# A change to a kernel

A Trainium2 kernel in raw Bass. Each change is traced through the code before it is run; then its result is given, and at the end why.

## The inputs

From the reference program:

~~~python
kernel_name = 'mk_rec_standalone_d1_rec_r8_619559'
_drawn_inputs = setup_inputs
def setup_inputs(seed: int=0):
    np.random.seed(seed)
    _w = jnp.asarray
    def _rec_inputs():
        import jax
        import jax.numpy as jnp
        _rk = jax.random.key(seed)
        r_x = -0.00154741 + 1.00114 * jax.random.normal(jax.random.fold_in(_rk, 1), (512, 64), jnp.float32)
        return r_x
    r_x = _rec_inputs()
    def _L0_rec_setup():
        import jax, jax.numpy as jnp
        import numpy as np
        import itertools
        LN_EPS = 1e-05
        def _combo_idx(d):
            pairs = np.array(list(itertools.combinations(range(d), 2)), dtype=np.int32)
            trips = np.array(list(itertools.combinations(range(d), 3)), dtype=np.int32)
            return (pairs, trips)
        key = jax.random.key(seed)
        k1, k2 = jax.random.split(key)
        d, batch, out_dim = (64, 512, 512)
        total = d + d * (d - 1) // 2 + d * (d - 1) * (d - 2) // 6
        x = jax.random.normal(k1, (batch, d), dtype=jnp.float32)
        W = jax.random.normal(k2, (total, out_dim), dtype=jnp.float32) * (1.0 / np.sqrt(total))
        b = jnp.zeros((out_dim,), dtype=jnp.float32)
        gamma = jnp.ones((out_dim,), dtype=jnp.float32)
        beta = jnp.zeros((out_dim,), dtype=jnp.float32)
        return {'x': x, 'W': W, 'b': b, 'gamma': gamma, 'beta': beta}
    _L0_rec_all = _L0_rec_setup()
    _L0_rec_in = {k: v for k, v in _L0_rec_all.items() if k in ('W', 'b', 'gamma', 'beta')}
    del _L0_rec_all
    return {'r_x': r_x, 'L0_rec_W': _L0_rec_in['W'], 'L0_rec_b': _L0_rec_in['b'], 'L0_rec_gamma': _L0_rec_in['gamma'], 'L0_rec_beta': _L0_rec_in['beta']}
def setup_inputs(seed=0):
    import zlib
    import numpy as np
    out = dict(_drawn_inputs(seed))
    spreads = {'L0_rec_b': (0.0, 0.1), 'L0_rec_gamma': (1.0, 0.2), 'L0_rec_beta': (0.0, 0.1)}
    factors = {}
    for name, (base, spread) in spreads.items():
        noise = np.random.default_rng([zlib.crc32(name.encode()), seed]).standard_normal(out[name].shape)
        drawn = base * np.exp(spread * noise) if base else spread * noise
        out[name] = jnp.asarray(drawn.astype(out[name].dtype))
    for name, factor in factors.items():
        out[name] = (out[name] * factor).astype(out[name].dtype)
    return out
~~~

## The kernel

This version passes the check below.

~~~python
from contextlib import ExitStack
import concourse.bass as bass
from concourse import mybir
F32 = mybir.dt.float32
F32R = mybir.dt.float32r
ALU = mybir.AluOpType
ACT = mybir.ActivationFunctionType
EPS = 1e-5
D, BATCH, OUT = 64, 512, 512
P = 128
BT = BATCH // P
PAIRS = D * (D - 1) // 2
TRIPLES = D * (D - 1) * (D - 2) // 6
TOTAL = D + PAIRS + TRIPLES
PT = -(-PAIRS // P)
LEAD = PT * P - PAIRS
def n_pairs(i):
    return (D - 1 - i) * (D - 2 - i) // 2
def first_pair(i):
    return PAIRS - (D - i) * (D - 1 - i) // 2
def first_triple(i):
    return TOTAL - (D - i) * (D - 1 - i) * (D - 2 - i) // 6
MIN_TILES = 2
GROUPS = sum(n_pairs(i) >= MIN_TILES * P for i in range(D))
SEGMENTS = []
_tiles = 0
for _n in range(MIN_TILES, PT):
    _gs = [g for g in range(GROUPS) if n_pairs(GROUPS - 1 - g) // P == _n]
    SEGMENTS.append((_n, _gs[0], len(_gs), _tiles))
    _tiles += _n * len(_gs)
PAIR_TILE0 = _tiles
PACK_TILE0 = PAIR_TILE0 + PT
RUNS = [(0, D - LEAD, 0, None, None)]
_row = D - LEAD
for _i in range(D - 2):
    _rows = n_pairs(_i) % P if _i < GROUPS else n_pairs(_i)
    if _rows:
        RUNS.append((_row, _rows, first_triple(_i), _i, LEAD + first_pair(_i + 1)))
        _row += _rows
PACKED = _row
PACKS = -(-PACKED // P)
LAST_ROWS = PACKED - (PACKS - 1) * P
def pieces(tile):
    out = []
    for at, rows, w, x, p in RUNS:
        lo, hi = max(at, tile * P), min(at + rows, (tile + 1) * P)
        if lo < hi:
            out.append((lo - tile * P, hi - lo, w + lo - at, x, None if p is None else p + lo - at))
    return out
def pair_runs(tile):
    out = []
    for j in range(D - 1):
        at = LEAD + first_pair(j)
        lo, hi = max(at, tile * P), min(at + D - 1 - j, (tile + 1) * P)
        if lo < hi:
            out.append((lo - tile * P, hi - lo, j, j + 1 + lo - at))
    return out
RING = 8
GATHER = 4
FSLOTS = 8
SELECTED = MIN_TILES
PACK_BATCH = PT
BATCHES = -(-PACKS // PACK_BATCH)
LAST = 5
def feature_at(tile):
    return tile + RING if tile < FSLOTS else PT + tile
def selections():
    import numpy as np
    sel = np.zeros((D, SELECTED * 2 * P), np.float32)
    for f in range(SELECTED):
        for p0, rows, j, k in pair_runs(PT - 1 - f):
            for r in range(rows):
                sel[j, f * 2 * P + p0 + r] = 1.0
                sel[k + r, f * 2 * P + P + p0 + r] = 1.0
    return sel
def build(nc, x, x_t, sel, w, b, gamma, beta, out):
    ctx = ExitStack()
    with ctx:
        def sb(name, shape, dt=F32):
            return ctx.enter_context(nc.sbuf_tensor(name, shape, dt))
        def sem(name):
            return ctx.enter_context(nc.semaphore(name))
        p_hi = sb("p_hi", [P, PT, BATCH], F32R)
        p_lo = sb("p_lo", [P, PT, BATCH], F32R)
        w_raw = sb("w_raw", [P, 2, PT, OUT])
        w_hi = sb("w_hi", [P, RING, OUT], F32R)
        w_lo = sb("w_lo", [P, RING, OUT], F32R)
        left = sb("left", [P, GATHER, BATCH])
        right = sb("right", [P, GATHER, BATCH])
        prod = sb("prod", [P, GATHER, BATCH])
        acc = sb("acc", [P, BT, OUT])
        x_col = sb("x_col", [P, BT, D])
        b_all = sb("b_all", [P, OUT])
        gamma_all = sb("gamma_all", [P, OUT])
        beta_all = sb("beta_all", [P, OUT])
        stats = sb("stats", [P, BT, 6])
        mean_var = sb("mean_var", [P, BT, 2])
        small = sb("small", [P, BT, 6])
        psum = ctx.enter_context(nc.psum_tensor("psum", [P, 2 * BT, OUT], F32))
        p_list = nc.dram_tensor("p_list", (PT * P, BATCH), F32, kind="Internal").ap()
        consts_in = sem("consts_in")
        start_in = [sem("start_in_x"), sem("start_in_sel")]
        selected = sem("selected")
        factor_copied = sem("factor_copied")
        gathered = [sem(f"gathered{s}") for s in range(GATHER)]
        packed_gathered = [sem(f"packed_gathered{s}") for s in range(GATHER)]
        norm_in = sem("norm_in")
        ones_set = sem("ones_set")
        prod_ready = sem("prod_ready")
        p_stored = sem("p_stored")
        feat_hi = sem("feat_hi")
        p_ready = sem("p_ready")
        f_ready = sem("f_ready")
        w_landed = sem("w_landed")
        pack_landed = [sem(f"pack_landed{s}") for s in range(BATCHES)]
        hi_ready = sem("hi_ready")
        lo_ready = sem("lo_ready")
        w_used = sem("w_used")
        drained = sem("drained")
        all_summed = [sem(f"all_summed{m}") for m in range(BT)]
        ln_step = sem("ln_step")
        veps_ready = sem("veps_ready")
        root_ready = sem("root_ready")
        normed = sem("normed")
        relu_done = sem("relu_done")
        stored = sem("stored")
        block = ctx.enter_context(nc.Block())
        def gather_dmas(f):
            s = f % GATHER
            first, second = [], []
            if f < PT:
                tile = PT - 1 - f
                if tile == 0:
                    first.append((left[0:LEAD, s, :], x_t[D - LEAD:D, :]))
                for p0, rows, j, k in pair_runs(tile):
                    first.append((left[p0:p0 + rows, s, :], x_t[j:j + 1, :].to_broadcast([rows, BATCH])))
                    second.append((right[p0:p0 + rows, s, :], x_t[k:k + rows, :]))
                return first, second
            for p0, rows, _, i, q in pieces(f - PT):
                if i is None:
                    first.append((left[p0:p0 + rows, s, :], x_t[0:rows, :]))
                else:
                    first.append((left[p0:p0 + rows, s, :], x_t[i:i + 1, :].to_broadcast([rows, BATCH])))
                    second.append((right[p0:p0 + rows, s, :], p_list[q:q + rows, :]))
            return first, second
        GATHER_DONE = [None] * SELECTED
        for f in range(SELECTED, PT + PACKS):
            signal = (gathered if f < PT else packed_gathered)[f % GATHER]
            earlier = max([v for s, v in GATHER_DONE[SELECTED:] if s is signal], default=0)
            GATHER_DONE.append((signal, earlier + 16 * sum(map(len, gather_dmas(f)))))
        ONES = {PT - 1: 1, PT: 2}
        def row_of_full(g, n):
            a = g + (D - GROUPS)
            return TOTAL - a * (a - 1) * (a - 2) // 6 - n * P
        def result(m):
            return (right, prod)[m // 2][:, m % 2, :]
        @block.sync
        def _(sp):
            def load(row, n, buf):
                src = w[bass.ds(row, n * P), :].rearrange("(t p) o -> p t o", p=P)
                sp.dma_start(w_raw[:, buf, 0:n, :], src).then_inc(w_landed, 16)
            sp.dma_start(left[0:D, SELECTED, :], x_t).then_inc(start_in[0], 16)
            before = []
            for n, g0, count, k0 in SEGMENTS:
                before += [k0 + n * c for c in range(count)]
            for n, g0, count, k0 in SEGMENTS:
                peel = 2 if g0 == 0 else 1
                for g in range(g0, g0 + peel):
                    if g >= 1:
                        sp.wait_ge(w_landed, 16 * g)
                    if g >= 2:
                        sp.wait_ge(lo_ready, before[g - 1])
                    load(row_of_full(g, n), n, g % 2)
                if count > peel:
                    with sp.Fori(g0 + peel, g0 + count) as g:
                        sp.wait_ge(w_landed, g * 16)
                        sp.wait_ge(lo_ready, (g - (g0 + 1)) * n + k0)
                        load(row_of_full(g, n), n, g % 2)
            sp.wait_ge(w_landed, 16 * GROUPS)
            sp.wait_ge(lo_ready, before[GROUPS - 1])
            sp.dma_start(w_raw[:, GROUPS % 2, :, :], w[D - LEAD:D - LEAD + PT * P, :].rearrange("(t p) o -> p t o", p=P)).then_inc(w_landed, 16)
            sp.wait_ge(p_stored, 16 * PT)
            for f in range(PT, PT + PACKS):
                sp.wait_ge(prod_ready, f - GATHER + 1)
                for dst, src in gather_dmas(f)[1]:
                    sp.dma_start(dst, src).then_inc(GATHER_DONE[f][0], 16)
            for m in range(BT):
                sp.wait_ge(relu_done, m + 1)
                sp.dma_start(out[m * P:(m + 1) * P, :], result(m)).then_inc(stored, 16)
            sp.wait_ge(stored, 16 * BT)
        @block.gpsimd
        def _(pool):
            def ones(f, value):
                nc.gpsimd.memset(right[0:(LEAD if f < PT else D - LEAD), f % GATHER, :], 1.0).then_inc(ones_set, 1)
            def gather(f):
                if f == SELECTED:
                    pool.wait_ge(selected, SELECTED)
                if f >= GATHER:
                    pool.wait_ge(prod_ready, f - GATHER + 1)
                if f in ONES:
                    ones(f, 1.0)
                for dst, src in sum(gather_dmas(f), []) if f < PT else []:
                    pool.dma_start(dst, src).then_inc(GATHER_DONE[f][0], 16)
            def store(f):
                tile = PT - 1 - f
                pool.wait_ge(prod_ready, f + 1)
                if f:
                    pool.wait_ge(p_stored, 16 * f)
                pool.dma_start(p_list[tile * P:(tile + 1) * P, :], prod[:, f % GATHER, :]).then_inc(p_stored, 16)
            for f in range(SELECTED, PT):
                gather(f)
                store(f - 2)
            pool.dma_start(gamma_all[:], gamma.to_broadcast([P, OUT])).then_inc(norm_in, 16)
            pool.dma_start(beta_all[:], beta.to_broadcast([P, OUT])).then_inc(norm_in, 16)
            for f in range(PT - 2, PT):
                store(f)
            gather(PT)
            for batch in range(BATCHES):
                pool.wait_ge(lo_ready, PAIR_TILE0 + PT * batch)
                for tile in range(PACK_BATCH * batch, min(PACKS, PACK_BATCH * (batch + 1))):
                    for p0, rows, row, _, _ in pieces(tile):
                        pool.dma_start(w_raw[p0:p0 + rows, (GROUPS + 1 + batch) % 2, tile % PACK_BATCH, :],
                                     w[row:row + rows, :]).then_inc(pack_landed[batch], 16)
        @block.scalar
        def _(act):
            def split_hi(raw, k, rows=P):
                act.wait_ge(w_used, k + 1)
                nc.scalar.copy(w_hi[0:rows, k % RING, :], raw).then_inc(hi_ready, 1)
            act.dma_start(right[0:D, SELECTED, 0:SELECTED * 2 * P], sel).then_inc(start_in[1], 16)
            act.dma_start(x_col[:], x.rearrange("(m p) d -> p m d", p=P)).then_inc(consts_in, 16)
            act.dma_start(b_all[:], b.to_broadcast([P, OUT])).then_inc(consts_in, 16)
            def hi_of_group(g, n, g0, k0):
                act.wait_ge(w_landed, g * 16 + 16)
                for t in range(n):
                    split_hi(w_raw[:, g % 2, n - 1 - t, :], (g - g0) * n + (k0 + t))
            hi_of_group(0, *SEGMENTS[0][:2], 0)
            for f in range(SELECTED):
                act.wait_ge(selected, f + 1)
                nc.scalar.copy(right[:, f, :], psum[:, BT + 2 * f + 1, :]).then_inc(factor_copied, 1)
            for n, g0, count, k0 in SEGMENTS:
                peel = 1 if g0 == 0 else 0
                with act.Fori(g0 + peel, g0 + count) as g:
                    hi_of_group(g, n, g0, k0)
            act.wait_ge(w_landed, 16 * (GROUPS + 1))
            def gather_left(f):
                act.wait_ge(prod_ready, f - GATHER + 1)
                for dst, src in gather_dmas(f)[0]:
                    act.dma_start(dst, src).then_inc(GATHER_DONE[f][0], 16)
            def gather_lefts(at):
                for j in range(PACKS):
                    if at == (0 if j < GATHER else feature_at(j - GATHER) + 1):
                        gather_left(PT + j)
            for t in range(PT):
                split_hi(w_raw[:, GROUPS % 2, t, :], PAIR_TILE0 + t)
                gather_lefts(t)
            for batch in range(BATCHES):
                tiles = range(PACK_BATCH * batch, min(PACKS, PACK_BATCH * (batch + 1)))
                act.wait_ge(pack_landed[batch], 16 * sum(len(pieces(t)) for t in tiles))
                for tile in tiles:
                    rows = P if tile < PACKS - 1 else LAST_ROWS
                    split_hi(w_raw[0:rows, (GROUPS + 1 + batch) % 2, tile % PACK_BATCH, :], PACK_TILE0 + tile, rows)
                    gather_lefts(PT + tile)
            for m in range(BT):
                act.wait_ge(veps_ready, m + 1)
                nc.scalar.activation(small[:, m, 1:2], small[:, m, 0:1], ACT.Sqrt).then_inc(root_ready, 1)
                act.wait_ge(normed, m + 1)
                o = result(m)
                nc.scalar.activation(o, o, ACT.Relu).then_inc(relu_done, 1)
        @block.vector
        def _(dve):
            dve.sem_inc(drained, 2 * BT)
            steps = [0]
            def after(ins):
                steps[0] += 1
                ins.then_inc(ln_step, 1)
                dve.wait_ge(ln_step, steps[0])
            def split_lo(raw, k, rows=P):
                dve.wait_ge(hi_ready, k + 1)
                nc.vector.tensor_tensor(w_lo[0:rows, k % RING, :], raw, w_hi[0:rows, k % RING, :].bitcast(F32),
                                        ALU.subtract).then_inc(lo_ready, 1)
            def multiply(f, rows=P):
                s = f % GATHER
                if f >= SELECTED:
                    dve.wait_ge(*GATHER_DONE[f])
                else:
                    dve.wait_ge(factor_copied, f + 1)
                if f in ONES:
                    dve.wait_ge(ones_set, ONES[f])
                if GATHER <= f < PT + GATHER:
                    dve.wait_ge(p_stored, 16 * (f - GATHER + 1))
                if f >= GATHER:
                    dve.wait_ge(prod_ready, f - GATHER + 1)
                nc.vector.tensor_tensor(prod[0:rows, s, :], left[0:rows, s, :] if f >= SELECTED else psum[:, BT + 2 * f, :], right[0:rows, s, :], ALU.mult).then_inc(prod_ready, 1)
                dve.wait_ge(prod_ready, f + 1)
            def split(f, hi, lo, ready, rows=P):
                s = f % GATHER
                nc.vector.tensor_copy(hi, prod[0:rows, s, :]).then_inc(feat_hi, 1)
                dve.wait_ge(feat_hi, f + 1)
                nc.vector.tensor_tensor(lo, prod[0:rows, s, :], hi.bitcast(F32), ALU.subtract).then_inc(ready, 1)
            def build_p(f):
                tile = PT - 1 - f
                multiply(f)
                split(f, p_hi[:, tile, :], p_lo[:, tile, :], p_ready)
            def drain(g, tiles, first=False):
                dve.wait_ge(w_used, tiles + RING)
                for m in range(BT):
                    if not first:
                        dve.wait_ge(drained, g * BT + (BT + m + 1))
                    nc.vector.scalar_tensor_tensor(
                        out=acc[:, m, :], in0=psum[:, (g % 2) * BT + m, :], scalar=x_col[:, m, bass.ds((GROUPS - 1) - g, 1)],
                        in1=b_all[:] if first else acc[:, m, :], op0=ALU.mult, op1=ALU.add).then_inc(drained, 1)
            def lo_of_group(g, n, g0, k0):
                for t in range(n):
                    split_lo(w_raw[:, g % 2, n - 1 - t, :], (g - g0) * n + (k0 + t))
            lo_of_group(0, *SEGMENTS[0][:2], 0)
            for f in range(SELECTED):
                build_p(f)
            for n, g0, count, k0 in SEGMENTS:
                peel = 2 if g0 == 0 else 0
                if peel:
                    lo_of_group(1, n, g0, k0)
                    dve.wait_ge(consts_in, 32)
                    drain(0, n, first=True)
                with dve.Fori(g0 + peel, g0 + count) as g:
                    lo_of_group(g, n, g0, k0)
                    drain(g - 1, (g - g0) * n + k0)
                build_p(n)
            def packed_lo(tile):
                rows = P if tile < PACKS - 1 else LAST_ROWS
                split_lo(w_raw[0:rows, (GROUPS + 1 + tile // PACK_BATCH) % 2, tile % PACK_BATCH, :], PACK_TILE0 + tile, rows)
            def packed_feature(tile):
                rows = P if tile < PACKS - 1 else LAST_ROWS
                f, s = PT + tile, tile % FSLOTS
                multiply(f, rows)
                dve.wait_ge(w_used, RING + (PAIR_TILE0 if tile < FSLOTS else PACK_TILE0 - FSLOTS) + tile + 1)
                split(f, p_hi[0:rows, s, :], p_lo[0:rows, s, :], f_ready, rows)
            for t in range(PT):
                split_lo(w_raw[:, GROUPS % 2, t, :], PAIR_TILE0 + t)
                if t == 0:
                    drain(GROUPS - 1, PAIR_TILE0)
                for tile in range(FSLOTS):
                    if feature_at(tile) == t:
                        packed_feature(tile)
            for tile in range(PACKS):
                packed_lo(tile)
                if tile >= FSLOTS:
                    packed_feature(tile)
            dve.wait_ge(norm_in, 32)
            dve.wait_ge(prod_ready, PT + PACKS)
            for m in range(BT):
                dve.wait_ge(all_summed[m], 1)
                h = acc[:, m, :]
                o = result(m)
                veps, root, y, yy, c, rstd = (small[:, m, c:c + 1] for c in range(6))
                dve.wait_ge(drained, (GROUPS + 1) * BT + m + 1)
                after(nc.vector.tensor_tensor(h, psum[:, (GROUPS % 2) * BT + m, :], h, ALU.add))
                after(nc.vector.bn_stats(stats[:, m, :], h))
                after(nc.vector.bn_aggr(mean_var[:, m, :], stats[:, m, :]))
                nc.vector.tensor_scalar(veps, mean_var[:, m, 1:2], EPS, None, ALU.add).then_inc(veps_ready, 1)
                after(nc.vector.scalar_tensor_tensor(out=o, in0=h, scalar=mean_var[:, m, 0:1], in1=gamma_all[:], op0=ALU.subtract, op1=ALU.mult))
                dve.wait_ge(root_ready, m + 1)
                after(nc.vector.reciprocal(y, root))
                after(nc.vector.scalar_tensor_tensor(out=yy, in0=y, scalar=veps, in1=y, op0=ALU.mult, op1=ALU.mult))
                after(nc.vector.tensor_scalar(c, yy, -0.5, 1.5, ALU.mult, ALU.add))
                after(nc.vector.tensor_tensor(rstd, y, c, ALU.mult))
                nc.vector.scalar_tensor_tensor(out=o, in0=o, scalar=rstd, in1=beta_all[:], op0=ALU.mult, op1=ALU.add).then_inc(normed, 1)
        @block.tensor
        def _(pe):
            assert FSLOTS % RING == 0
            pe.sem_inc(w_used, RING)
            pe.wait_ge(start_in[0], 16)
            pe.wait_ge(start_in[1], 16)
            for c in range(2 * SELECTED):
                last = nc.tensor.matmul(psum[:, BT + c, :], right[0:D, SELECTED, c * P:(c + 1) * P], left[0:D, SELECTED, :],
                                        start=True, stop=True)
                if c % 2:
                    last.then_inc(selected, 1)
            def k_tile(hi, lo, k, bank, start, stop, rows=P, batch_tiles=range(BT)):
                wh = w_hi[0:rows, k % RING, :]
                wl = w_lo[0:rows, k % RING, :]
                for m in batch_tiles:
                    cols = slice(m * P, (m + 1) * P)
                    nc.tensor.matmul(psum[:, bank + m, :], hi[:, cols], wh, start=start, stop=False)
                    nc.tensor.matmul(psum[:, bank + m, :], hi[:, cols], wl, start=False, stop=False)
                    last = nc.tensor.matmul(psum[:, bank + m, :], lo[:, cols], wh, start=False, stop=stop)
                return last
            for n, g0, count, k0 in SEGMENTS:
                with pe.Fori(g0, g0 + count) as g:
                    pe.wait_ge(drained, g * BT + BT)
                    for t in range(n):
                        k = (g - g0) * n + (k0 + t)
                        if n == MIN_TILES or t == n - 1:
                            pe.wait_ge(p_ready, t + 1)
                        pe.wait_ge(lo_ready, k + 1)
                        last = k_tile(p_hi[:, PT - 1 - t, :], p_lo[:, PT - 1 - t, :], k, (g % 2) * BT, t == 0, t == n - 1)
                        last.then_inc(w_used, 1)
            bank = (GROUPS % 2) * BT
            pe.wait_ge(p_ready, PT)
            pe.wait_ge(drained, (GROUPS + 1) * BT)
            for t in range(PT):
                pe.wait_ge(lo_ready, PAIR_TILE0 + t + 1)
                k_tile(p_hi[:, t, :], p_lo[:, t, :], PAIR_TILE0 + t, bank, t == 0, False).then_inc(w_used, 1)
            def packed(tile, at):
                pe.wait_ge(f_ready, tile + 1)
                pe.wait_ge(lo_ready, tile + (PACK_TILE0 + 1))
                k_tile(p_hi[:, at % FSLOTS, :], p_lo[:, at % FSLOTS, :], PACK_TILE0 + at, bank, False, False).then_inc(w_used, 1)
            rounds = (PACKS - LAST) // FSLOTS
            with pe.Fori(0, rounds * FSLOTS, FSLOTS) as tile:
                for at in range(FSLOTS):
                    packed(tile + at, at)
            for tile in range(rounds * FSLOTS, PACKS - LAST):
                packed(tile, tile)
            for m in range(BT):
                for tile in range(PACKS - LAST, PACKS):
                    rows = P if tile < PACKS - 1 else LAST_ROWS
                    if m == 0:
                        pe.wait_ge(f_ready, tile + 1)
                        pe.wait_ge(lo_ready, PACK_TILE0 + tile + 1)
                    last = k_tile(p_hi[0:rows, tile % FSLOTS, :], p_lo[0:rows, tile % FSLOTS, :], PACK_TILE0 + tile, bank,
                                  False, tile == PACKS - 1, rows, [m])
                last.then_inc(all_summed[m], 1)
def kernel(r_x, L0_rec_W, L0_rec_b, L0_rec_gamma, L0_rec_beta):
    import concourse.bacc as bacc
    import numpy as np
    from concourse.bass_utils import run_bass_kernel_spmd
    nc = bacc.Bacc("TRN2", target_bir_lowering=False, num_devices=1)
    r_x = np.asarray(r_x)
    arrays = {
        "x": np.ascontiguousarray(r_x),
        "x_t": np.ascontiguousarray(r_x.T),
        "sel": selections(),
        "w": np.ascontiguousarray(L0_rec_W),
        "b": np.ascontiguousarray(L0_rec_b).reshape(1, -1),
        "gamma": np.ascontiguousarray(L0_rec_gamma).reshape(1, -1),
        "beta": np.ascontiguousarray(L0_rec_beta).reshape(1, -1),
    }
    args = [nc.dram_tensor(name, a.shape, mybir.dt.from_np(a.dtype), kind="ExternalInput").ap() for name, a in arrays.items()]
    args.append(nc.dram_tensor("out", (BATCH, OUT), F32, kind="ExternalOutput").ap())
    build(nc, *args)
    result = run_bass_kernel_spmd(nc, [arrays], core_ids=[0])
    return result.results[0]["out"]
~~~

## The check

Each version is built for the chip and then run in the instruction-level simulator with its race detector on. The run must end, and the outputs must be finite and agree with the reference within bounds. A version can fail by a data race, a semaphore race, a deadlock, NaN or inf, wrong values, a read of memory that it has not written, or a refusal by the build. The simulator fills memory that was never written with NaN and refuses most reads of bytes that still belong to an earlier tile.

## Change 1, to the kernel above

~~~diff
--- before.py
+++ after.py
@@ -20,7 +20,7 @@
     return PAIRS - (D - i) * (D - 1 - i) // 2
 def first_triple(i):
     return TOTAL - (D - i) * (D - 1 - i) * (D - 2 - i) // 6
-MIN_TILES = 2
+MIN_TILES = 3
 GROUPS = sum(n_pairs(i) >= MIN_TILES * P for i in range(D))
 SEGMENTS = []
 _tiles = 0
@@ -58,7 +58,7 @@
 RING = 8
 GATHER = 4
 FSLOTS = 8
-SELECTED = MIN_TILES
+SELECTED = 2
 PACK_BATCH = PT
 BATCHES = -(-PACKS // PACK_BATCH)
 LAST = 5
~~~

### Trace

1. The hunks, without judgement.
 - Hunk 1: `MIN_TILES = 3`. It feeds `GROUPS`, `SEGMENTS`, `PAIR_TILE0`, `RUNS`, `PACKS` and the PE test `n == MIN_TILES`. Touched by these: `w_raw` parity, the PSUM bank half of the last accumulation, and the counts of `w_used`, `lo_ready` and `p_ready`.
 - Hunk 2: `SELECTED = 2`. It was `MIN_TILES`, so its value stays 2. It sets the `sel` width, the gather start and the first `build_p` loop.

2. Constants. With m = 63 - i, `n_pairs` is m(m-1)/2. The test is now at least 384: m = 28 gives 378 and m = 29 gives 406, so `GROUPS` is 35 (it was 40). Tile counts run as 3 for m = 29..32 and 4 for m = 33..36, up to 15 for m = 63. The first segment is (3, 0, 4, 0). The tiles sum to 280, so `PAIR_TILE0` = 280 and `PACK_TILE0` = 296. PACKED = 32 + (38010 - 35840) + 3654 = 5856, so `PACKS` = 46, `LAST_ROWS` = 96 and `BATCHES` = 3.

3. Do shapes still fit? `sel` is 64 by 2·2·128 = 512, which fits `right[0:D, SELECTED, 0:512]`. No SBUF tensor is sized by `MIN_TILES` or `PACKS`, so space is unchanged. PSUM is still 8 banks. The first segment has 4 groups, so the peels of 2 on SP and DVE and 1 on ACT leave loops with trips. The build has no new operand to object to.

4. Does the odd `GROUPS` break parity? The pair tiles are loaded into `w_raw[:, GROUPS % 2]`, buffer 1, and ACT and DVE read the same expression. Batch 0 goes to (35+1)%2 = 0. PE takes `bank = (GROUPS % 2) * BT` = 4, and the final DVE addition reads `(GROUPS % 2) * BT + m`, the same half. The last group, 34, sits in buffer 0 and banks 0-3, opposite on both counts. Parity is consistent.

5. Which features does DVE build? `for f in range(SELECTED): build_p(f)` gives f = 0, 1. After that each segment ends in `build_p(n)`, and n now begins at 3: f = 3, 4, ..., 15. Earlier n began at 2, which supplied f = 2. No call in the DVE block now builds f = 2. Does anyone else raise `p_ready`? Only the split inside `build_p` carries it, so the total is 15, not `PT` = 16.

6. PE, group 0, n = 3. `drained` starts at 8, so `pe.wait_ge(drained, 4)` passes. Since `n == MIN_TILES`, every t waits on `p_ready` at t + 1.
 - t = 0: `p_ready` 1, `lo_ready` 1; reads `p_hi[:, 15]`; `w_used` goes 8 to 9.
 - t = 1: `p_ready` 2; `w_used` becomes 10.
 - t = 2: waits for `p_ready` 3. After the two early builds the count is 2.

7. Can DVE get from 2 to 3 meanwhile? Its order is group 0 splits, `build_p(0)`, `build_p(1)`, `lo_of_group(1, ...)`, `consts_in` 32, then `drain(0, n, first=True)`. The splits of k = 3..5 need `hi_ready` 4..6. ACT needs `w_used` 4..6 for them, met by the initial 8, and `w_landed` 32, met by the second load. The two `consts_in` DMAs come from ACT's start. So DVE reaches `dve.wait_ge(w_used, tiles + RING)` = 11. PE stands at 10 and gives the eleventh only after t = 2. The next build, `build_p(3)`, is behind this wait and the whole loop. DVE waits on PE and PE on DVE.

8. Do the other queues free either? Pool issues gather(2), store(0), gather(3), store(1), gather(4), then store(2) waits `prod_ready` 3, which needs a third multiply; it stops. ACT goes on to later groups until `w_used` 11 blocks k = 10. SP waits for `lo_ready`. None of them increments `p_ready` or `w_used` apart from PE and DVE.

9. Could a race arrive before the halt? Group 1 in banks 4-7 could threaten the selector results, for its `drained` wait of 8 passes at once. PE never leaves group 0, and group 0's first `p_ready` wait already follows feature 0. Selector matmuls write banks 4..7; ACT, which reads 5 and 7, waits on `selected`, raised on completion of the second matmul of a pair, and DVE, which reads 4 and 6, waits on `factor_copied`, raised by ACT's copy behind that wait. The Trainium skill's PSUM page makes collisions a same-bank matter, and reads of the first pair run beside writes of the second in other banks. `w_raw` buffer 0 is reloaded for g = 2 only after `lo_ready` 3, which is after ACT's and DVE's reads. No race appears before the halt.

10. Weighing. The cycle of step 7 holds on every schedule: PE needs a third `p_ready`, whose producer f = 2 is never issued and whose next candidate f = 3 sits behind a wait on PE. The forecast is a deadlock in the first group.

Verdict before the run: it deadlocks (chance of passing: 2 in 100).

### Result

The version deadlocked.

~~~text
DeadlockException: Deadlock detected!
simulate(): machine quiescent with 9 timeline(s) still parked — deadlock:
  Core 0: PE waits for DVE, DVE waits for PE.
  The program has branches, so an instruction said to be still to come may never run.
  Core 0: PE is stuck at I-7318 (RegisterAlu, just before kernel.py:383): p_ready (Sem118) is 2 and must be >= 3. DVE I-3511 (TensorTensor, kernel.py:299) would add 1, but comes 40 instructions after I-3348, where DVE is stuck; 12 more instructions would add to it.
  Core 0: DVE is stuck at I-3348 (TensorScalarPtr, kernel.py:309): w_used (Sem126) is 10 and must be >= 11. PE I-7289 (Matmult, kernel.py:385) adds 1 on each pass of its loop, and PE is stuck in that loop at I-7318; 141 more instructions would add to it.
  Core 0: ACT is stuck at I-11029 (FusedRegOps, just before kernel.py:228): w_used (Sem126) is 10 and must be >= 11. PE I-7289 (Matmult, kernel.py:385) adds 1 on each pass of its loop, and PE is stuck in that loop at I-7318; 141 more instructions would add to it.
  Core 0: PL is stuck at I-720 (EventSemaphore, just before kernel.py:209): prod_ready (Sem115) is 2 and must be >= 3. DVE I-3507 (TensorTensor, kernel.py:293) would add 1, but comes 38 instructions after I-3348, where DVE is stuck; 58 more instructions would add to it.
  Core 0: SP is stuck at I-104 (DMACopy, kernel.py:161
~~~

## Trying a fix

Steps 5, 6 and 7 found this fault. `p_ready` is 2 and must be >= 3 on PE, since no call builds f = 2; DVE stands at `w_used` 10, needs >= 11, and so never reaches `build_p(3)`. The repair must build f = 2 before `drain(0, n, first=True)`.

~~~diff
--- before.py
+++ after.py
@@ -314,5 +314,5 @@
                     split_lo(w_raw[:, g % 2, n - 1 - t, :], (g - g0) * n + (k0 + t))
             lo_of_group(0, *SEGMENTS[0][:2], 0)
-            for f in range(SELECTED):
+            for f in range(MIN_TILES):
                 build_p(f)
             for n, g0, count, k0 in SEGMENTS:
~~~

Features 0 to 2 now precede the first drain and the segments supply 3 to 15, so `p_ready` reaches 16. Feature 2 waits only on Pool's gather, which needs `selected` 2, already given by PE, so no new cycle appears. Raising `SELECTED` instead would overrun the 512 columns and the 8 banks. Buffer parity, ring counts with `PACK_TILE0` 296 and the last 96 rows recount correctly. The remaining risk is a fault hidden behind the early halt in the 46 packed tiles. Chance of passing: 91 in 100.

The patched version passed the check.

The run confirms that a third early build closes the wait and that the 46 packed tiles pass with `GROUPS` at 35; the patched version was not run on a chip. The patch cures the fault and keeps both values of the change. DVE's splits for group 1 now stand behind `build_p(2)` and its gather. Between `lo_of_group(1, n, g0, k0)` and the first drain, `build_p(2)` would likely serve too; no run tested that place.

## Why change 1 failed

The rule that decides the case is that a wait never ends when its producer sits behind a wait for an increment that the waiter gives only after its own wait. It comes from the code's own semaphore order. Before the change, `SELECTED = MIN_TILES` protected these lines: the segments' `build_p(n)` began at the index where `for f in range(SELECTED)` stopped, so the features had no gap. A chip would hang too, by that same order; that is not run.

The trace in hindsight. Steps 5 to 7 decided it, and the result bears out their waits on PE and DVE. It also confirms step 8 for Pool and ACT. The SP line is cut off before its wait, so "SP waits for `lo_ready`" stays likely only, though the code agrees. The recount gives 35 groups, 280 tiles, 46 packs and 96 last rows, as in step 2. Step 4's parity holds, and the patched version passed with those counts.

To carry over. When a constant that two loops share is split in two, list the indices that both loops together produce and look for a gap. A gap is a fault wherever the consumer needs the missing index or the full count. It closes a cycle where the consumer waits for that count before it gives an increment that the producer needs to reach its next build.
